# A change to a kernel

A Trainium2 kernel in raw Bass. Each change is traced through the code before it is run; then its result is given, and at the end why.

## The inputs

From the reference program:

~~~python
kernel_name = 'mk_gnn_resnorm_d2_gnn_r16_8ba629'
~~~

The reference program's inputs, by name, type and shape:

~~~text
x: float32 [6250, 64]
src: int32 [200000]
dst: int32 [200000]
edge_attr_16: float32 [200000, 16]
L0_gnn_W_l1: float32 [128, 64]
L0_gnn_b_l1: float32 [128]
L0_gnn_W_r1: float32 [128, 64]
L0_gnn_W_l2: float32 [64, 128]
L0_gnn_b_l2: float32 [64]
L0_gnn_W_r2: float32 [64, 128]
L1_gnn_W0: float32 [64, 144]
L1_gnn_b0: float32 [64]
L1_gnn_W1: float32 [64, 144]
L1_gnn_b1: float32 [64]
L1_gnn_W2: float32 [64, 144]
L1_gnn_b2: float32 [64]
L1_gnn_g0: float32 [64]
L1_gnn_be0: float32 [64]
L1_gnn_g1: float32 [64]
L1_gnn_be1: float32 [64]
~~~

## The kernel

This version passes the check below. Parts that the changes do not touch are left out, as marked.

~~~python
import math
from contextlib import ExitStack
import concourse.bass as bass
from concourse import mybir
N = 6250
E = 200000
NT = 49
NP = NT * 128
D = 8
NW = 782
W1 = D * NT
SW = 256
NST = 25
LASTW = NW * D - 24 * SW
TAIL = N - 48 * 128
LO = 2048.0
CS = 1 / 8
EPS = 1e-5
SLOTS = []
for _w in range(NW):
    _n = E * (math.sqrt(min((_w + 1) * D, N) / N) - math.sqrt(_w * D / N))
    SLOTS.append(math.ceil((_n + 5 * math.sqrt(_n)) / 128))
FIRST = [sum(SLOTS[:w]) for w in range(NW + 1)]
NS = FIRST[NW]
TS = -(-NS // 128)
NSP = TS * 128
BAND = {}
for _w in range(NW):
    _mu = [E * (math.sqrt(min(_w * D + i, N) / N) - math.sqrt(_w * D / N)) for i in range(D + 1)]
    for _j in range(SLOTS[_w]):
        _in = [i for i in range(D) if _mu[i + 1] + 5 * math.sqrt(_mu[i + 1]) > 128 * _j
               and _mu[i] - 5 * math.sqrt(_mu[i]) < 128 * (_j + 1)]
        BAND[FIRST[_w] + _j] = (min(_in), max(_in) + 1) if _j else (0, D)
BS = 16
QUEUE = [[], []]
PLACE = {}
for _w in range(NW):
    for _k in range(FIRST[_w], FIRST[_w + 1]):
        _q = int(_k > FIRST[_w])
        PLACE[_k] = (_q, len(QUEUE[_q]))
        QUEUE[_q].append(_k)
# ... lines 42 to 47 stand in the diff
NR = E // RW
GS = 64
NG = -(-NS // GS)
RB = 3
NB = 13
f32, f16, f8, i32, u8, u16 = mybir.dt.float32, mybir.dt.float16, mybir.dt.float8e4, mybir.dt.int32, mybir.dt.uint8, mybir.dt.uint16
ALU = mybir.AluOpType
ACT = mybir.ActivationFunctionType
AX = mybir.AxisListType
def stage_width(s):
    return SW if s < NST - 1 else LASTW
def blk(b):
    return 512 if b < NB - 1 else LASTW
def scratch(x):
    return x[:].rearrange("p a b -> p (a b)").bitcast(f32).rearrange("p (a b) -> p a b", b=64)
def gnn(nc, ins, out):
    ctx = ExitStack()
    with ctx:
        def sb(name, shape, dt=f32):
            return ctx.enter_context(nc.sbuf_tensor(name, shape, dt))
        def sem(name):
            return ctx.enter_context(nc.semaphore(name))
        m = {
            "adj": nc.dram_tensor("adj", [NST, 128, NT * SW], f8, kind="Internal").ap(),
            "ea_sum": nc.dram_tensor("ea_sum", [33, NP], f32, kind="Internal").ap(),
            "edges": nc.dram_tensor("edges", [EP], i32, kind="Internal").ap(),
            "ends": nc.dram_tensor("ends", [NR], i32, kind="Internal").ap(),
# ... lines 75 to 81 stand in the diff
            "ident": sb("ident", [128, 128]),
            "sel": sb("sel", [128, 128]),
            "istk": sb("istk", [128, 64]),
            "scl": sb("scl", [128, 4]),
            "wl1": sb("wl1", [128, 128]),
            "wr1": sb("wr1", [64, 128]),
            "w2": sb("w2", [128, 128]),
            "b1": sb("b1", [128, 1]),
            "b2": sb("b2", [128, 64]),
            "ws": [sb(f"ws{i}", [128, 64]) for i in range(3)],
            "wc": [sb(f"wc{i}", [97, 64]) for i in range(3)],
            "gb": sb("gb", [64, 4]),
            "flag": sb("flag", [1, 2], i32),
            "s_w": sem("s_w"),
        }
        build(nc, ins, m)
        layers(nc, ins, m, out)
def build(nc, ins, m):
    ctx = ExitStack()
    with ctx:
        def sb(name, shape, dt=f32):
            return ctx.enter_context(nc.sbuf_tensor(name, shape, dt))
        def ps(name, shape, dt=f32):
            return ctx.enter_context(nc.psum_tensor(name, shape, dt))
        def sem(name):
            return ctx.enter_context(nc.semaphore(name))
        keyT = sb("keyT", [128, NSP], f16)
        loT = sb("loT", [128, NSP], f16)
        dstT = sb("dstT", [128, NSP], f16)
        iotak = sb("iotak", [128, W1, 4], f16)
        over = sb("over", [128, NW // 2])
        startr = sb("startr", [1, NW], i32)
        PW = [ps(f"PW{i}", [128, 2, 512]) for i in range(3)]
        PA = [ps(f"PA{i}", [33, 512]) for i in range(2)]
        prepare(nc, ins, m, keyT, loT, dstT, iotak, startr, PW, PA)
        NARROW = max(b - a for a, b in (BAND[k] for k in QUEUE[1])) * NT
        oh_key = [[sb("ohk0", [128, BS // 4, W1, 4], f16)[:],
                   m["Xop"][1][:].rearrange("p a b -> p (a b)").rearrange("p (g v s) -> p g v s", v=W1, s=4)],
                  [sb(f"ohn{i}", [128, BS // 4, NARROW, 4], f16)[:] for i in range(2)]]
        oh_lo = sb("oh_lo", [128, 4, BS // 4, 128, 4], f16)
        oh_dst = sb("oh_dst", [128, 4, BS // 4, D, 4], f16)
        eaf = sb("eaf", [128, 3, GS, 16])
        ead = sb("ead", [128, 2, GS, 16])
        ea16 = sb("ea16", [128, 3, GS, 33], f16)
        stage = sb("stage", [128, 2, NT * SW], f8)
        eas = sb("eas", [33, 2, SW])
        big = sb("big", [128, 2 * NST + 1])
        bits = sb("bits", [128, NT * SW // 8], u16)
        junk = sb("junk", [128, NT * SW // 4], f8)
# ... lines 131 to 144 left out
        s_st = [sem(f"s_st{i}") for i in range(2)]
# ... lines 146 to 149 left out
        for w in range(NW):
            k = FIRST[w]
            while k < FIRST[w + 1]:
                g = k // GS
                e = min(FIRST[w + 1], (g + 1) * GS)
# ... lines 155 to 157 left out
        def load(eng, who, g, sems):
            if g >= 3:
                eng.wait_ge(s_cv, g - 2)
            for w, a, e in pieces[who][g]:
                v = eng.value_load(startr[0:1, w:w + 1], min_val=0, max_val=E)
                n = e - a
                src = ins["ea"][bass.ds(v + 128 * (a - FIRST[w]), 128 * n), :]
                eng.dma_start(eaf[:, g % 3, a - g * GS:e - g * GS, :],
                              src.rearrange("(j e) f -> e j f", e=128)).then_inc(sems[g % 3], 16)
        def last_pair(st):
            return min(16 * st + 16, NW // 2)
# ... lines 169 to 174 left out
        def _(g_):
# ... lines 176 to 178 left out
            for g in range(NG):
# ... lines 180 to 185 left out
                nc.gpsimd.tensor_tensor(ead[:, g % 2, 0:n, :], eaf[:, g % 3, 0:n, :], ea16[:, g % 3, 0:n, 0:16],
                                        ALU.subtract).then_inc(s_df, 1)
        @block.vector
        def _(v):
            nc.vector.memset(bits[:], 0).then_inc(s_bits, 1)
            def search(st):
                v.wait_ge(s_wev, last_pair(st))
                n = NT * stage_width(st) // 4
# ... lines 194 to 199 left out
            for i, (k, q, b) in enumerate(BATCHES):
                while FIRST[2 * last_pair(st)] + 4 * BS <= k:
                    search(st)
                    st += 1
                slots = QUEUE[q][b * BS:(b + 1) * BS]
                if b >= 2:
                    v.wait_ge(s_pe, QUEUE[q][(b - 1) * BS - 1] + 1)
                r = 2 * q + b % 2
                c = COL[q] + b * BS
                width = max(e - a for a, e in (BAND[s] for s in slots)) * NT
                for n, table, out in ((128, loT, oh_lo[:, r]), (D, dstT, oh_dst[:, r]),
                                      (width, keyT, oh_key[q][b % 2][:, :, 0:width, :])):
                    shape = [128, BS // 4, n, 4]
                    last = nc.vector.tensor_tensor(
                        out, iotak[:, 0:n, :].rearrange("p (o v) s -> p o v s", o=1).broadcast_to(shape),
                        table[:, c:c + BS].rearrange("p (g o s) -> p g o s", o=1, s=4).broadcast_to(shape),
                        ALU.is_equal)
                last.then_inc(s_oh, 1)
            v.wait_ge(s_wev, NW // 2)
            nc.vector.tensor_reduce(orr[:, 0:1], over[:], AX.X, ALU.add).then_inc(s_fv, 1)
# ... lines 220 to 222 left out
            nc.vector.tensor_single_scalar(bits[:], bits[:], 0x4040, ALU.bitwise_and).then_inc(s_fv, 1)
# ... lines 224 to 227 left out
            nc.vector.tensor_reduce(orr[:, 1:2], big[:], AX.X, ALU.add).then_inc(s_fv, 1)
            v.wait_ge(s_fp, 1)
            nc.vector.tensor_single_scalar(fl[:, 0:1], PW[0][0:1, 0, 0:1], E * CS, ALU.is_equal)
            nc.vector.tensor_single_scalar(fl[:, 1:2], PW[0][0:1, 1, 0:1], CS / 2, ALU.is_lt).then_inc(s_fv, 1)
# ... lines 232 to 234 left out
            nc.vector.tensor_single_scalar(m["flag"][:, 0:1], fl[:, 2:3], 0.5, ALU.is_lt)
        @block.tensor
        def _(pe):
            ready = 0
            for w in range(NW):
# ... lines 240 to 244 left out
                for k in range(FIRST[w], FIRST[w + 1]):
# ... lines 246 to 248 left out
                    kind, i = PLACE[k]
                    b, x, s = i // BS, i % BS // 4, i % 4
                    if TURN[kind, b] >= ready:
                        ready = TURN[kind, b] + 1
                        pe.wait_ge(s_oh, ready)
                    r = 2 * kind + b % 2
                    lo, hi = BAND[k]
                    start, stop = k == FIRST[w], k == FIRST[w + 1] - 1
                    nc.tensor.matmul(PW[q % 3][:, w % 2, lo * NT:hi * NT], oh_lo[:, r, x, :, s],
                                     oh_key[kind][b % 2][:, x, 0:(hi - lo) * NT, s], start=start, stop=stop)
                    c = w % 32 * D
                    nc.tensor.matmul(PA[st % 2][:, c:c + D], ea16[:, g % 3, k - g * GS, :], oh_dst[:, r, x, :, s],
                                     start=start, stop=stop).then_inc(s_pe, 1)
            pe.wait_ge(s_fv, 4)
            nc.tensor.matmul(PW[0][0:1, 0, 0:1], orr[:, 0:1], m["scl"][:, 3:4], start=True, stop=True)
            nc.tensor.matmul(PW[0][0:1, 1, 0:1], orr[:, 1:2], m["scl"][:, 3:4], start=True, stop=True).then_inc(s_fp, 1)
        @block.scalar
        def _(act):
            waiting = []
            def high(g):
# ... lines 269 to 274 left out
                nc.scalar.copy(ea16[:, g % 3, 0:n, 0:16], eaf[:, g % 3, 0:n, :]).then_inc(s_hi, 1)
# ... lines 276 to 282 left out
            def search(st, i):
                n = NT * stage_width(st) // 4
                if st or i:
                    act.wait_ge(s_big, 2 * st + i)
                nc.scalar.activation(junk[:, 0:n], stage[:, st % 2, n * i:n * (i + 1)], ACT.Relu, bias=-15.0 * CS, saturate=False,
                                     accum_out=big[:, 2 * st + i:2 * st + i + 1]).then_inc(s_big, 1)
            act.wait_ge(s_one, 1)
            g = 0
            for q in range(NW // 2):
                while g < NG and GS * (g - 1) < FIRST[2 * q + 2]:
                    high(g)
                    g += 1
                st, o = q // 16, q % 16 * 16
                n = stage_width(st)
                act.wait_ge(s_pe, FIRST[2 * q + 2])
                if o == 0 and st >= 2:
                    act.wait_ge(s_st[st % 2], 16 * (st // 2))
                    act.wait_ge(s_bits, 2 * (st - 1) + 1)
                view = stage[:, st % 2, 0:NT * n].rearrange("p (h d) -> p h d", h=NT)
                nc.scalar.activation(
                    view[:, :, o:o + 16].rearrange("p h (b d) -> p h b d", b=2),
                    PW[q % 3][:, :, 0:W1].rearrange("p b (d h) -> p h b d", h=NT), ACT.Copy, scale=CS,
                    accum_out=over[:, q:q + 1], saturate=False).then_inc(s_wev, 1)
                low()
                if st and q % 16 in (1, 4):
                    act.wait_ge(s_wev, 16 * st)
                    search(st - 1, q % 16 // 4)
                if q + 1 == last_pair(st):
                    if st >= 2:
                        act.wait_ge(s_eo[st % 2], 16 * (st // 2))
                    nc.scalar.copy(eas[:, st % 2, 0:n], PA[st % 2][:, 0:n]).then_inc(s_eas, 1)
                    act.wait_ge(s_wev, q + 1)
                    act.dma_start(m["adj"][st, :, 0:NT * n].bitcast(u8), stage[:, st % 2, 0:NT * n].bitcast(u8)).then_inc(s_st[st % 2], 16)
                    act.wait_ge(s_eas, st + 1)
                    act.dma_start(m["ea_sum"][:, st * SW:st * SW + n], eas[:, st % 2, 0:n]).then_inc(s_eo[st % 2], 16)
            act.wait_ge(s_wev, NW // 2)
            search(NST - 1, 0)
            search(NST - 1, 1)
            for i in range(2):
                act.wait_ge(s_st[i], 16 * (13 - i))
                act.wait_ge(s_eo[i], 16 * (13 - i))
def prepare(nc, ins, m, keyT, loT, dstT, iotak, startr, PW, PA):
    ctx = ExitStack()
    with ctx:
        def sb(name, shape, dt=f32):
            return ctx.enter_context(nc.sbuf_tensor(name, shape, dt))
# ... lines 329 to 348 stand in the diff
        s_in = sem("s_in")
        s_ends = sem("s_ends")
        s_er = sem("s_er")
# ... lines 352 to 390 stand in the diff
        @block.scalar
        def _(act):
            act.dma_start(m["ident"][:], ins["c_id"]).then_inc(s_wl, 16)
            act.dma_start(m["R"][:], ins["x"].rearrange("(t p) f -> p t f", p=128)).then_inc(s_x, 16)
            act.dma_start(iotak[:], ins["c_iotak"].rearrange("p (a b) -> p a b", b=4)).then_inc(s_wl, 16)
            for key in ("sel", "istk", "scl", "wl1", "wr1", "w2", "b1", "gb"):
                act.dma_start(m[key][:], ins["c_" + key]).then_inc(s_wl, 16)
            act.dma_start(m["b2"][:], ins["c_b2"].broadcast_to([128, 64])).then_inc(s_wl, 16)
            for i in range(3):
                act.dma_start(m["ws"][i][:], ins[f"c_ws{i}"]).then_inc(s_wl, 16)
                act.dma_start(m["wc"][i][:], ins[f"c_wc{i}"]).then_inc(s_wl, 16)
            for i in range(13):
# ... lines 403 to 423 stand in the diff
            s_own = sem("s_own")
            def own(instr):
# ... lines 426 to 472 stand in the diff
            pe.wait_ge(s_wl, 16 * 17)
            for i in range(13):
                n = min(4, NT - 4 * i)
                if i >= 2:
                    pe.wait_ge(s_xc, i - 1)
                for t in range(n):
# ... lines 479 to 492 stand in the diff
        def sb(name, shape, dt=f32):
            return ctx.enter_context(nc.sbuf_tensor(name, shape, dt))
        def ps(name, shape, dt=f32):
            return ctx.enter_context(nc.psum_tensor(name, shape, dt))
        def sem(name):
            return ctx.enter_context(nc.semaphore(name))
        t = {
            "Ares": sb("Ares", [128, RB, 2, NT * SW], f8),
            "Aring": sb("Aring", [128, 2, 2, NT * SW], f8),
            "S": sb("S", [128, 2, 512]),
            "rc": sb("rc", [128, 2, 512]),
            "cnt": sb("cnt", [16, NW * D // 16]),
            "hT": sb("hT", [128, 2, 512]),
            "dd": sb("dd", [128, 2, 4, 64]),
            "sq": sb("sq", [128, 2, 4, 64]),
            "st": sb("st_", [128, 2, 4, 4]),
            "bst": sb("bst", [64, NB, 6]),
            "bag": sb("bag", [64, 8]),
            "PM": [ps(f"PM{i}", [128, 512]) for i in range(2)],
            "PC": ps("PC", [128, 512]),
            "PH": [ps(f"PH{i}", [128, 512]) for i in range(2)],
            "PG": [ps(f"PG{i}", [128, 4, 128]) for i in range(2)],
            "PB": ps("PB", [64, 512]),
            "gi": sb("gi", [128, 1], i32),
            "gd": sb("gd", [128, 1], i32),
            "gf": sb("gf", [128, 1]),
            "msg": sb("msg", [128, 64]),
            "s_ar": [[sem(f"s_ar{i}_{h}") for h in range(2)] for i in range(2)],
            "s_res": [sem(f"s_res{i}") for i in range(RB)],
            "s_mm": sem("s_mm"),
            "s_cd": sem("s_cd"),
        }
        sets = [{}, {}, {}]
        def pick(k):
# ... lines 527 to 531 left out
        general(nc, ins, m, t, -1, pick(2))
        setup(nc, ins, m, t, sem, lambda: list(sets[2].values()))
        for p in range(5):
            general(nc, ins, m, t, p, pick(2))
# ... lines 536 to 538 left out
def general(nc, ins, m, t, p, sem):
    gi, gd, gf, msg = (t[k] for k in ("gi", "gd", "gf", "msg"))
    goh, gio = t["hT"][:, 0, :], t["hT"][:, 1, :]
    rows = 17 if p < 0 else 64
    flat = [x[0:rows, :] for x in t["PM"]] + [t["PC"][0:rows, :]] + [x[0:rows, :] for x in t["PH"]]
    flat += [x[0:rows].rearrange("p a b -> p (a b)") for x in t["PG"]]
# ... lines 545 to 555 left out
    s_e = sem("e")
# ... lines 557 to 561 left out
    with nc.Block() as block:
        @block.sync
        def _(sp):
            v = sp.value_load(m["flag"][0:1, 0:1], min_val=0, max_val=1)
            with sp.If(v == 1):
                sp.dma_start(gio, ins["c_iotaf"]).then_inc(s_y0, 16)
# ... lines 568 to 570 left out
                for half in halves:
                    with sp.Fori(0, nch) as c:
                        sp.wait_ge(s_free, 1).then_inc(s_free, -1)
                        e = bass.ds(c * 128, 128)
                        sp.dma_start(gi[:], ins["src"][e].rearrange("(p o) -> p o", o=1)).then_inc(s_idx, 16)
                        sp.dma_start(gd[:], ins["dst"][e].rearrange("(p o) -> p o", o=1)).then_inc(s_idx, 16)
                        if p < 0:
                            sp.dma_start(msg[:, 0:16], ins["ea"][e, :]).then_inc(s_idx, 16)
                    for b in half:
                        sp.wait_ge(s_e, b + 1)
# ... lines 581 to 592 left out
        def _(g):
            v = g.value_load(m["flag"][0:1, 0:1], min_val=0, max_val=1)
            with g.If(v == 1):
                if p >= 1:
                    g.wait_ge(s_yd, 16)
                src = ins["x"] if p <= 0 else m["y_d"]
                for half in halves:
                    with g.Fori(0, nch):
# ... lines 601 to 603 left out
                        else:
                            g.wait_ge(s_idx, 32).then_inc(s_idx, -32)
                            nc.gpsimd.indirect_dma_start(
                                out=msg[:], out_offset=None, in_=src,
                                in_offset=bass.IndirectOffsetOnAxis(ap=gi[:, 0:1], axis=0)).then_inc(s_gat, 16)
# ... lines 609 to 613 left out
        def _(v):
            f = v.value_load(m["flag"][0:1, 0:1], min_val=0, max_val=1)
            with v.If(f == 1):
                if p >= 1:
                    X = m["Xop"][p % 2]
                    nc.vector.scalar_tensor_tensor(scratch(m["Xop"][(p + 1) % 2]), X[:, :, 64:128], 1 / LO,
                                                   X[:, :, 0:64], ALU.mult, ALU.add).then_inc(s_y, 1)
# ... lines 621 to 624 left out
                for h, half in enumerate(halves):
# ... lines 626 to 628 left out
                    with v.Fori(0, nch):
# ... lines 630 to 632 left out
                        for b in half:
                            v.wait_ge(s_go, 1).then_inc(s_go, -1)
                            nc.vector.tensor_scalar(goh, gio, gf[:, 0:1], -512.0 * b, ALU.subtract,
                                                    ALU.is_equal).then_inc(s_oh, 1)
# ... lines 637 to 642 left out
                    for i, b in enumerate(half):
# ... lines 644 to 646 left out
                        if p in (0, 1):
# ... lines 648 to 653 left out
                            nc.vector.tensor_tensor(goh[0:64, 0:n], flat[i][:, 0:n], w, ALU.mult).then_inc(s_k, 1)
                            v.wait_ge(s_k, 4 + 3 * b)
                            v.sem_inc(s_e, 1)
                        elif p >= 2:
                            nc.vector.tensor_tensor(goh[0:64, 0:n], flat[i][:, 0:n],
                                                    m["F"][0:64, b * 512:b * 512 + n], ALU.add).then_inc(s_e, 1)
                        else:
                            nc.vector.tensor_copy(goh[0:rows, 0:n], flat[i][:, 0:n]).then_inc(s_e, 1)
# ... lines 662 to 665 left out
        def _(pe):
            v = pe.value_load(m["flag"][0:1, 0:1], min_val=0, max_val=1)
            with pe.If(v == 1):
                pe.wait_ge(s_k, 1)
                for h, half in enumerate(halves):
                    if h:
                        pe.wait_ge(s_zz, 2)
                    for i, b in enumerate(half):
                        last = nc.tensor.matmul(flat[i], msg[:, 0:rows], goh, start=True, stop=False)
                    last.then_inc(s_k2, 1)
                    with pe.Fori(0, nch):
                        for i, b in enumerate(half):
                            pe.wait_ge(s_oh, 1).then_inc(s_oh, -1)
                            nc.tensor.matmul(flat[i], msg[:, 0:rows], goh, start=False,
                                             stop=False).then_inc(s_go, 1)
                    pe.wait_ge(s_zz, 2 * h + 1)
                    for i, b in enumerate(half):
                        last = nc.tensor.matmul(flat[i], msg[:, 0:rows], goh, start=False, stop=True)
                    last.then_inc(s_z, 1)
# ... lines 685 to 691 left out
def setup(nc, ins, m, t, sem, past):
# ... lines 693 to 699 left out
    with nc.Block() as block:
# ... lines 701 to 706 left out
        def _(sp):
            sp.dma_start(t["cnt"][:], m["ea_sum"][32, 0:NW * D].rearrange("(p c) -> p c", p=16)).then_inc(s_cl, 16)
            sp.dma_start(m["F"][64:97, 0:NW * D], m["ea_sum"][:, 0:NW * D]).then_inc(s_ea, 16)
# ... lines 710 to 715 left out
        def _(v):
# ... lines 717 to 721 left out
            nc.vector.tensor_single_scalar(t["cnt"][:], t["cnt"][:], 1 / CS, ALU.mult).then_inc(s_cr, 1)
            nc.vector.tensor_tensor(m["R"][:], m["R"][:],
                                    m["b2"][:].rearrange("p (o f) -> p o f", o=1).broadcast_to([128, NT, 64]),
                                    ALU.add)
            v.wait_ge(m["s_w"], 16 * 17)
            nc.vector.tensor_scalar(m["wl1"][:], m["wl1"][:], m["scl"][:, 0:1], None, ALU.mult)
            for i in range(3):
                nc.vector.tensor_scalar(m["ws"][i][:], m["ws"][i][:], m["scl"][:, 0:1], None, ALU.mult)
                nc.vector.tensor_scalar(m["wc"][i][:], m["wc"][i][:], m["scl"][0:97, 1:2], None,
                                        ALU.mult).then_inc(s_sc, 1)
        @block.tensor
        def _(pe):
            pe.wait_ge(s_sc, 3)
            for i in range(3):
                last = nc.tensor.matmul(t["PB"][:, i:i + 1], m["wc"][i][64:97, :], m["scl"][64:97, 2:3], start=True,
                                        stop=True)
            last.then_inc(s_bp, 1)
        @block.scalar
        def _(act):
            act.wait_ge(s_bp, 1)
            nc.scalar.copy(t["bag"][:, 4:7], t["PB"][:, 0:3])
def propagate(nc, m, t, p, sem, out, past):
    F, R, Xop, Xnew = m["F"], m["R"], m["Xop"][p % 2], m["Xop"][(p + 1) % 2]
    S, rc, hT, dd, sq, stt = (t[k] for k in ("S", "rc", "hT", "dd", "sq", "st"))
    PM, PC, PH, PG = t["PM"], t["PC"], t["PH"], t["PG"]
    conv = p - 2
    s_c = [sem("c0"), sem("c1")]
    s_r = sem("r")
    s_S = sem("S")
# ... lines 751 to 757 left out
    s_v = sem("v")
# ... lines 759 to 761 left out
    s_t = sem("t")
# ... lines 763 to 771 left out
    with nc.Block() as block:
        @block.sync
        def _(sp):
            def factors(b):
# ... lines 776 to 779 left out
                rows = 128 if p <= 1 else 64
                sp.dma_start(rc[0:rows, b % 2, 0:n], src.broadcast_to([rows, n])).then_inc(s_c[b % 2], 16)
# ... lines 782 to 794 left out
            for b in range(RB, NB):
# ... lines 796 to 802 left out
                for h in range(2 if nxt < NB - 1 else 1):
                    n = stage_width(2 * nxt + h)
                    sp.dma_start(t["Aring"][:, i, h, 0:NT * n], m["adj"][2 * nxt + h, :, 0:NT * n]).then_inc(
# ... lines 806 to 837 left out
        def _(pe):
            def main(b):
# ... lines 840 to 853 left out
                for h in range(NT):
                    if b < NB - 1:
                        rhs = a.rearrange("p s (h d) -> p s h d", h=NT)[:, :, h, :]
                        o = PM[b % 2][:, 0:n].rearrange("p (s d) -> p s d", s=2)
                    else:
                        rhs = a[:, 0, 0:NT * n].rearrange("p (h d) -> p h d", h=NT)[:, h, :]
                        o = PM[b % 2][:, 0:n]
                    last = nc.tensor.matmul(o, Xop[:, h, :], rhs, start=h == 0, stop=h == NT - 1)
                last.then_inc(t["s_mm"], 1)
            def post(b):
# ... lines 864 to 873 left out
                elif p == 1:
                    if b >= 2:
                        pe.wait_ge(s_v, b - 1)
                    q, P = tiles(b)
                    for j in range(q):
                        last = nc.tensor.matmul(PG[b % 2][0:P, j, 0:64], S[:, b % 2, j * 128:j * 128 + P],
                                                m["istk"][:], start=True, stop=True)
                    last.then_inc(s_g, 1)
# ... lines 882 to 887 left out
            def post2(b):
                n, P = tiles(b)
                if p == 0:
# ... lines 891 to 893 left out
                    for j in range(n):
                        last = nc.tensor.matmul(PG[b % 2][0:P, j, :], hT[:, b % 2, j * 128:j * 128 + P],
                                                m["w2"][:], start=True, stop=True)
                    last.then_inc(s_g, 1)
                elif p == 1:
# ... lines 899 to 901 left out
                    for j in range(n):
                        last = nc.tensor.transpose(t["PB"][:, j * 128:j * 128 + P], R[0:P, 4 * b + j, :],
                                                   m["ident"][0:P, 0:P])
                    last.then_inc(s_t, 1)
                elif p == 4:
                    pe.wait_ge(s_hr, b + 1)
                    if b >= 2:
                        pe.wait_ge(s_v, b - 1)
                    for j in range(n):
                        last = nc.tensor.transpose(PG[b % 2][0:P, j, 0:64],
                                                   F[0:64, b * 512 + j * 128:b * 512 + j * 128 + P],
                                                   m["ident"][0:64, 0:64])
                    last.then_inc(s_g, 1)
# ... lines 915 to 922 left out
        def _(v):
            k = [0]
            s_own = sem("own")
            def own(instr):
                k[0] += 1
                instr.then_inc(s_own, 1)
                v.wait_ge(s_own, k[0])
            def norm(b, P, n, final):
                x = R[0:P, 4 * b:4 * b + n, :]
                d, q, s = dd[0:P, b % 2, 0:n, :], sq[0:P, b % 2, 0:n, :], stt[0:P, b % 2]
                def wide(a):
                    return a.rearrange("p (n o) -> p n o", o=1).broadcast_to([P, n, 64])
                own(nc.vector.tensor_reduce(s[:, 0, 0:n], x, AX.X, ALU.add))
                own(nc.vector.tensor_single_scalar(s[:, 1, 0:n], s[:, 0, 0:n], -1.0 / 64, ALU.mult))
                if final and b >= 2:
                    v.wait_ge(s_o[b % 2], 16 * (b // 2))
                own(nc.vector.tensor_tensor(d, x, wide(s[:, 1, 0:n]), ALU.add))
                own(nc.vector.tensor_tensor(q, d, d, ALU.mult))
                nc.vector.tensor_reduce(s[:, 2, 0:n], q, AX.X, ALU.add).then_inc(s_a, 1)
                v.wait_ge(s_a2, b + 1)
                own(nc.vector.reciprocal(s[:, 1, 0:n], s[:, 3, 0:n]))
                return nc.vector.tensor_tensor(d if final else x, d, wide(s[:, 1, 0:n]), ALU.mult)
            def sums(b):
# ... lines 946 to 949 left out
                v.wait_ge(s_c[b % 2], 16 * (b // 2 + 1))
                if p <= 1:
                    nc.vector.tensor_tensor(S[:, b % 2, 0:n], PM[b % 2][:, 0:n], rc[:, b % 2, 0:n],
                                            ALU.mult).then_inc(s_S, 1)
                    v.wait_ge(s_S, b + 1)
                    v.sem_inc(s_r, 1)
                else:
                    nc.vector.tensor_single_scalar(S[64:128, b % 2, 0:n], PM[b % 2][64:128, 0:n], 1 / CS, ALU.mult)
                    nc.vector.scalar_tensor_tensor(S[0:64, b % 2, 0:n], PM[b % 2][0:64, 0:n], 1 / CS,
                                                   F[0:64, c:c + n], ALU.mult, ALU.add).then_inc(s_S, 1)
                    v.wait_ge(s_S, b + 1)
                    nc.vector.scalar_tensor_tensor(F[0:64, c:c + n], rc[0:64, b % 2, 0:n], 1.0, F[0:64, c:c + n],
                                                   ALU.add, ALU.mult).then_inc(s_r, 1)
            def rest(b):
                n, P = tiles(b)
                c = slice(4 * b, 4 * b + n)
                pg = PG[b % 2][0:P, 0:n]
                def split(x):
                    own(nc.vector.tensor_copy(Xnew[0:P, c, 0:64], x))
                    low = sq[0:P, b % 2, 0:n, :]
                    own(nc.vector.tensor_tensor(low, x, Xnew[0:P, c, 0:64], ALU.subtract))
                    nc.vector.tensor_single_scalar(Xnew[0:P, c, 64:128], low, LO, ALU.mult)
                if p == 0:
                    v.wait_ge(s_g, b + 1)
                    nc.vector.tensor_tensor(R[0:P, c, :], pg[:, :, 64:128], R[0:P, c, :], ALU.add)
                    split(pg[:, :, 0:64])
                    v.sem_inc(s_gd, 1)
                elif p == 1:
                    v.wait_ge(s_g, b + 1)
                    nc.vector.tensor_tensor(R[0:P, c, :], pg[:, :, 0:64], R[0:P, c, :], ALU.add).then_inc(s_v, 1)
                    v.wait_ge(s_v, b + 1)
# ... lines 981 to 983 left out
                elif p in (2, 3):
                    v.wait_ge(s_hr, b + 1)
                    w = blk(b) if b < NB - 1 else TAIL
                    nc.vector.bn_stats(t["bst"][:, b, :], F[0:64, b * 512:b * 512 + w]).then_inc(s_v, 1)
                else:
                    v.wait_ge(s_g, b + 1)
                    nc.vector.tensor_tensor(R[0:P, c, :], pg[:, :, 0:64], R[0:P, c, :], ALU.add).then_inc(s_v, 1)
                    v.wait_ge(s_v, b + 1)
# ... lines 992 to 998 left out
            if p in (2, 3):
                bag, l = t["bag"], p - 2
                v.wait_ge(s_v, NB)
                own(nc.vector.bn_aggr(bag[:, 0:2], t["bst"][:]))
                nc.vector.tensor_single_scalar(bag[:, 2:3], bag[:, 1:2], EPS, ALU.add).then_inc(s_a, 1)
                v.wait_ge(s_a2, 1)
                own(nc.vector.reciprocal(bag[:, 2:3], bag[:, 3:4]))
                own(nc.vector.tensor_tensor(bag[:, 2:3], bag[:, 2:3], m["gb"][:, 2 * l:2 * l + 1], ALU.mult))
                own(nc.vector.tensor_tensor(bag[:, 1:2], bag[:, 0:1], bag[:, 2:3], ALU.mult))
                nc.vector.tensor_tensor(bag[:, 3:4], m["gb"][:, 2 * l + 1:2 * l + 2], bag[:, 1:2], ALU.subtract)
# ... lines 1009 to 1012 left out
        def copy_back(act, b):
            act.wait_ge(s_t, b + 1)
            nc.scalar.copy(F[0:64, b * 512:b * 512 + blk(b)], t["PB"][:, 0:blk(b)]).then_inc(s_te, 1)
# ... lines 1016 to 1048 left out
def normalise(nc, m, t, p, sem):
    F, Xop, low, bag = m["F"], m["Xop"][(p + 1) % 2], t["sq"], t["bag"]
    s_a = sem("na")
    s_t = sem("nt")
    s_y = sem("ny")
    s_v = sem("nv")
# ... lines 1055 to 1057 left out
    with nc.Block() as block:
        @block.scalar
        def _(act):
            for b in range(NB + 2):
# ... lines 1062 to 1065 left out
                if b >= 2:
                    n, P = tiles(b - 2)
                    act.wait_ge(s_v, b - 1)
# ... lines 1069 to 1071 left out
        def _(pe):
            for b in range(NB):
                n, P = tiles(b)
                pe.wait_ge(s_a, b + 1)
                if b >= 2:
                    pe.wait_ge(s_v, b - 1)
                for j in range(n):
                    last = nc.tensor.transpose(t["PG"][b % 2][0:P, j, 0:64],
                                               F[0:64, b * 512 + j * 128:b * 512 + j * 128 + P],
                                               m["ident"][0:64, 0:64])
                last.then_inc(s_t, 1)
        @block.vector
        def _(v):
            for b in range(NB):
                n, P = tiles(b)
                c = slice(4 * b, 4 * b + n)
                x = t["PG"][b % 2][0:P, 0:n, 0:64]
                v.wait_ge(s_t, b + 1)
                nc.vector.tensor_copy(Xop[0:P, c, 0:64], x).then_inc(s_y, 1)
                v.wait_ge(s_y, b + 1)
                if b >= 2:
                    v.wait_ge(s_l, b - 1)
                nc.vector.tensor_tensor(low[0:P, b % 2, 0:n, :], x, Xop[0:P, c, 0:64], ALU.subtract).then_inc(s_v, 1)
def kernel(**inputs):
    import numpy as np
    import concourse.bacc as bacc
    from concourse.bass_utils import run_bass_kernel_spmd
    a = {k: np.asarray(v) for k, v in inputs.items()}
    arr = {
        "src": np.pad(a["src"], (0, EP - E)),
        "dst": np.pad(a["dst"], (0, EP - E), constant_values=2 * N),
        "ea": np.pad(a["edge_attr_16"], ((0, EP - E), (0, 0))),
        "x": np.pad(a["x"], ((0, NP - N), (0, 0))),
        "c_wl1": np.concatenate([a["L0_gnn_W_l1"].T] * 2, 0),
        "c_wr1": a["L0_gnn_W_r1"].T,
        "c_w2": np.concatenate([a["L0_gnn_W_l2"].T, a["L0_gnn_W_r2"].T], 1),
        "c_b1": a["L0_gnn_b_l1"][:, None],
        "c_b2": a["L0_gnn_b_l2"][None, :],
        "c_gb": np.stack([a["L1_gnn_g0"], a["L1_gnn_be0"], a["L1_gnn_g1"], a["L1_gnn_be1"]], 1),
    }
    for i in range(3):
        w, b = a[f"L1_gnn_W{i}"], a[f"L1_gnn_b{i}"]
        arr[f"c_ws{i}"] = np.concatenate([w[:, 64:128].T] * 2, 0)
        arr[f"c_wc{i}"] = np.concatenate([w[:, 0:64].T, w[:, 128:144].T, w[:, 128:144].T, b[None, :]], 0)
# ... lines 1116 to 1124 stand in the diff
    arr["c_id"] = eye
    sel = np.zeros((128, 128), np.float32)
    sel[96] = 1
    arr["c_sel"] = sel
    arr["c_istk"] = np.concatenate([eye[:64, :64], eye[:64, :64] / np.float32(LO)], 0)
    scl = np.ones((128, 4), np.float32)
    scl[64:, 0] = 1 / LO
    scl[80:96, 1] = 1 / LO
    scl[0:33, 2] = 0
    scl[32, 2] = 1
    scl[64:80, 2] = 1
    scl[80:96, 2] = 0
    scl[96, 2] = 1
    arr["c_scl"] = scl
    nc = bacc.Bacc("TRN2", target_bir_lowering=False, num_devices=1)
    arrays, ins = {}, {}
    for name, v in arr.items():
        v = np.ascontiguousarray(v)
        arrays["in_" + name] = v
        ins[name] = nc.dram_tensor("in_" + name, v.shape, mybir.dt.from_np(v.dtype), kind="ExternalInput").ap()
    out = nc.dram_tensor("out", [N, 64], f32, kind="ExternalOutput").ap()
    gnn(nc, ins, out)
    r = run_bass_kernel_spmd(nc, [arrays], core_ids=[0])
    return r.results[0]["out"]
~~~

## The check

Each version is built for the chip and then run in the instruction-level simulator with its race detector on. The run must end, and the outputs must be finite and agree with the reference within bounds. A version can fail by a data race, a semaphore race, a deadlock, NaN or inf, wrong values, a read of memory that it has not written, or a refusal by the build. The simulator fills memory that was never written with NaN and refuses most reads of bytes that still belong to an earlier tile.

## Change 1, to the kernel above

~~~diff
--- before.py
+++ after.py
@@ -42,6 +42,13 @@
 COL = [0, -(-NW // BS) * BS]
 BATCHES = sorted((QUEUE[_q][_b], _q, _b // BS) for _q in range(2) for _b in range(0, len(QUEUE[_q]), BS))
 TURN = {(_q, _b): _i for _i, (_k, _q, _b) in enumerate(BATCHES)}
+WT = -(-NW // 128)
+WIN = [0] * NSP
+for _q in range(2):
+    for _i, _k in enumerate(QUEUE[_q]):
+        WIN[COL[_q] + _i] = next(w for w in range(NW) if FIRST[w] <= _k < FIRST[w + 1])
+XT = NW // 128
+SPREAD = [(t, kt) for t in range(XT, TS) for kt in sorted({w // 128 for w in WIN[t * 128:(t + 1) * 128]})]
 assert COL[1] + -(-len(QUEUE[1]) // BS) * BS <= TS * 128
 EP = -(-(E + 128 * max(SLOTS)) // 128) * 128
 RW = 250
@@ -75,7 +82,7 @@
             "y_d": nc.dram_tensor("y_d", [NP, 64], f32, kind="Internal").ap(),
             "agg": nc.dram_tensor("agg", [64, NB * 512], f32, kind="Internal").ap(),
             "rc_d": nc.dram_tensor("rc_d", [NW * D], f32, kind="Internal").ap(),
-            "starts": nc.dram_tensor("starts", [NSP], i32, kind="Internal").ap(),
+            "starts": nc.dram_tensor("starts", [WT * 128], i32, kind="Internal").ap(),
             "F": sb("F", [97, NP]),
             "Xop": [sb(f"Xop{i}", [128, NT, 128], f16) for i in range(2)],
             "R": sb("R", [128, NT, 64]),
@@ -329,20 +336,26 @@
         def sem(name):
             return ctx.enter_context(nc.semaphore(name))
         C = EP // 128
+        GRP = [(t0, min(4, TS - t0)) for t0 in range(0, TS, 4)]
         sn = sb("sn", [128, C], i32)
         dn = sb("dn", [128, C], i32)
         pk = dn
         ends = sb("ends_sb", [128, NR], i32)
+        cww = sb("cww", [128, WT])
         cw = sb("cw", [128, TS])
         coff = sb("coff", [128, TS])
         ckb = sb("ckb", [128, TS])
+        cp = sb("cp", [128, 1])
+        win = sb("win", [128, NSP], f16)
+        M = sb("M", [128, len(SPREAD), 128])
         jk = sb("jk", [128, 2, NR], f16)
-        L = sb("L", [128, TS])
-        Li = sb("Li", [128, TS], i32)
-        G = sb("G", [128, TS, RW], i32)
-        c2 = sb("c2", [128, TS])
-        st = sb("st", [128, TS])
+        L = sb("L", [128, WT])
+        Li = sb("Li", [128, WT], i32)
+        G = sb("G", [128, WT, RW], i32)
+        c2 = sb("c2", [128, WT])
+        st = sb("st", [128, WT])
         sti = sb("sti", [128, TS], i32)
+        wsti = sb("wsti", [128, WT], i32)
         rows = sb("rows", [128, TS, 128], i32)
         ti = sb("ti", [128, 3, TS, 128], i32)
         nat = sb("nat", [128, 3, TS, 128])
@@ -352,39 +365,44 @@
         s_c = sem("s_c")
         s_pk = sem("s_pk")
         s_pkd = sem("s_pkd")
-        s_v = sem("s_v")
         s_L = sem("s_L")
         s_G = sem("s_G")
         s_sti = sem("s_sti")
         s_std = sem("s_std")
         s_str = sem("s_str")
-        s_rows = sem("s_rows")
-        s_nat = sem("s_nat")
-        s_tp = sem("s_tp")
-        s_tc = sem("s_tc")
+        s_rows = [sem(f"s_rows{i}") for i in range(len(GRP))]
+        s_win = sem("s_win")
+        s_M = sem("s_M")
+        s_st = sem("s_st")
+        s_sp = sem("s_sp")
+        s_d = sem("s_d")
+        s_n = [sem(f"s_n{a}") for a in range(3)]
+        s_t = [sem(f"s_t{a}") for a in range(3)]
+        s_e = [sem(f"s_e{a}") for a in range(3)]
         s_tx = sem("s_tx")
         s_xc = sem("s_xc")
         s_x = sem("s_x")
         s_wl = m["s_w"]
-        order = [(a, t0, min(4, TS - t0)) for a in range(3) for t0 in range(0, TS, 4)]
         block = ctx.enter_context(nc.Block())
         @block.sync
         def _(sp):
             with nc.allow_non_contiguous_dma(reason="a number a row"):
                 sp.dma_start(m["ends"].rearrange("(a o) -> a o", o=1),
                              ins["dst"][0:E].rearrange("(a b) -> a b", b=RW)[:, RW - 1:RW]).then_inc(s_ends, 16)
+            sp.dma_start(win[:], ins["c_win"].broadcast_to([128, NSP])).then_inc(s_win, 16)
+            sp.dma_start(cp[:], ins["c_p"]).then_inc(s_win, 16)
+            sp.dma_start(cww[:], ins["c_ww"]).then_inc(s_win, 16)
+            sp.wait_ge(s_ends, 16)
+            sp.dma_start(ends[:], m["ends"].rearrange("(o a) -> o a", o=1).broadcast_to([128, NR])).then_inc(s_er, 16)
             sp.dma_start(sn[:], ins["src"].rearrange("(p c) -> p c", p=128)).then_inc(s_in, 16)
             sp.dma_start(dn[:], ins["dst"].rearrange("(p c) -> p c", p=128)).then_inc(s_in, 16)
-            sp.dma_start(cw[:], ins["c_w"]).then_inc(s_c, 16)
-            sp.dma_start(coff[:], ins["c_off"]).then_inc(s_c, 16)
-            sp.dma_start(ckb[:], ins["c_kb"]).then_inc(s_c, 16)
-            sp.wait_ge(s_ends, 16)
-            sp.dma_start(ends[:], m["ends"].rearrange("(o a) -> o a", o=1).broadcast_to([128, NR])).then_inc(s_er, 16)
+            for a, name in ((cw, "c_w"), (coff, "c_off"), (ckb, "c_kb")):
+                sp.dma_start(a[:], ins[name]).then_inc(s_c, 16)
             sp.wait_ge(s_pk, 1)
             sp.dma_start(m["edges"].rearrange("(p c) -> p c", p=128), pk[:]).then_inc(s_pkd, 16)
-            sp.wait_ge(s_sti, 1)
+            sp.wait_ge(s_st, 1)
             with nc.allow_non_contiguous_dma(reason="small table"):
-                sp.dma_start(m["starts"].rearrange("(t p) -> p t", p=128), sti[:]).then_inc(s_std, 16)
+                sp.dma_start(m["starts"].rearrange("(t p) -> p t", p=128), wsti[:]).then_inc(s_std, 16)
             sp.wait_ge(s_std, 16)
             sp.dma_start(startr[:], m["starts"][0:NW].rearrange("(o a) -> o a", o=1)).then_inc(s_str, 16)
             sp.wait_ge(s_str, 16)
@@ -403,21 +421,27 @@
                 n = min(4, NT - 4 * i)
                 act.wait_ge(s_tx, i + 1)
                 nc.scalar.copy(m["F"][0:64, i * 512:i * 512 + n * 128], PW[i % 2][0:64, 0, 0:n * 128]).then_inc(s_xc, 1)
-            act.wait_ge(s_v, 2)
-            nc.scalar.copy(nat[:, 1], ti[:, 1]).then_inc(s_nat, 1)
+            for i, (t0, n) in enumerate(GRP):
+                act.wait_ge(s_d, i + 1)
+                nc.scalar.copy(nat[:, 1, t0:t0 + n], ti[:, 1, t0:t0 + n]).then_inc(s_n[1], 1)
+                act.wait_ge(s_t[1], i + 1)
+                nc.scalar.copy(loT[:, t0 * 128:(t0 + n) * 128], PW[1][:, 1, 0:n * 128]).then_inc(s_e[1], 1)
         @block.gpsimd
         def _(g):
-            g.wait_ge(s_L, 1)
-            for t in range(TS):
+            for t in range(WT):
+                g.wait_ge(s_L, t + 1)
                 nc.gpsimd.indirect_dma_start(
                     out=G[:, t, :], out_offset=None, in_=ins["dst"][0:E].rearrange("(a b) -> a b", b=RW),
                     in_offset=bass.IndirectOffsetOnAxis(ap=Li[:, t:t + 1], axis=0)).then_inc(s_G, 16)
             g.wait_ge(s_sti, 1)
             g.wait_ge(s_pkd, 16)
-            for t in range(TS):
-                nc.gpsimd.indirect_dma_start(
-                    out=rows[:, t, :], out_offset=None, in_=m["edges"].rearrange("(n o) -> n o", o=1),
-                    in_offset=bass.IndirectOffsetOnAxis(ap=sti[:, t:t + 1], axis=0)).then_inc(s_rows, 16)
+            for i, (t0, n) in enumerate(GRP):
+                for t in range(t0, t0 + n):
+                    if t == XT:
+                        g.wait_ge(s_sti, 2)
+                    nc.gpsimd.indirect_dma_start(
+                        out=rows[:, t, :], out_offset=None, in_=m["edges"].rearrange("(n o) -> n o", o=1),
+                        in_offset=bass.IndirectOffsetOnAxis(ap=sti[:, t:t + 1], axis=0)).then_inc(s_rows[i], 16)
         @block.vector
         def _(v):
             k = [0]
@@ -426,47 +450,57 @@
                 k[0] += 1
                 instr.then_inc(s_own, 1)
                 v.wait_ge(s_own, k[0])
+            v.wait_ge(s_win, 48)
+            for i, (t, kt) in enumerate(SPREAD):
+                last = nc.vector.tensor_scalar(M[:, i, :], win[:, t * 128:(t + 1) * 128], cp[:, 0:1], 128.0 * kt,
+                                               ALU.subtract, ALU.is_equal)
+            last.then_inc(s_M, 1)
+            v.wait_ge(s_er, 16)
+            for t in range(WT):
+                own(nc.vector.tensor_scalar(jk[:, t % 2, :], ends[:], cww[:, t:t + 1], None, ALU.is_lt, ALU.add,
+                                            accum_out=L[:, t:t + 1]))
+                own(nc.vector.tensor_single_scalar(L[:, t:t + 1], L[:, t:t + 1], float(NR - 1), ALU.min))
+                nc.vector.tensor_copy(Li[:, t:t + 1], L[:, t:t + 1]).then_inc(s_L, 1)
             v.wait_ge(s_in, 32)
             own(nc.vector.tensor_single_scalar(pk[:], dn[:], 13, ALU.logical_shift_left))
             nc.vector.tensor_tensor(pk[:], pk[:], sn[:], ALU.bitwise_or).then_inc(s_pk, 1)
-            v.wait_ge(s_c, 48)
-            v.wait_ge(s_er, 16)
-            for t in range(TS):
-                own(nc.vector.tensor_scalar(jk[:, t % 2, :], ends[:], cw[:, t:t + 1], None, ALU.is_lt, ALU.add,
-                                            accum_out=L[:, t:t + 1]))
-            own(nc.vector.tensor_single_scalar(L[:], L[:], float(NR - 1), ALU.min))
-            nc.vector.tensor_copy(Li[:], L[:]).then_inc(s_L, 1)
-            own(nc.vector.scalar_tensor_tensor(st[:], L[:], float(RW), coff[:], ALU.mult, ALU.add))
             v.wait_ge(s_x, 16)
             X, rest = m["Xop"][0], scratch(m["Xop"][1])
             own(nc.vector.tensor_copy(X[:, :, 0:64], m["R"][:]))
             own(nc.vector.tensor_tensor(rest, m["R"][:], X[:, :, 0:64], ALU.subtract))
             own(nc.vector.tensor_single_scalar(X[:, :, 64:128], rest, LO, ALU.mult))
-            v.wait_ge(s_G, 16 * TS)
-            for t in range(TS):
-                own(nc.vector.tensor_scalar(jk[:, t % 2, 0:RW], G[:, t, :], cw[:, t:t + 1], None, ALU.is_lt, ALU.add,
+            v.wait_ge(s_G, 16 * WT)
+            for t in range(WT):
+                own(nc.vector.tensor_scalar(jk[:, t % 2, 0:RW], G[:, t, :], cww[:, t:t + 1], None, ALU.is_lt, ALU.add,
                                             accum_out=c2[:, t:t + 1]))
-            nc.vector.tensor_tensor(sti[:], st[:], c2[:], ALU.add).then_inc(s_sti, 1)
-            v.wait_ge(s_rows, 16 * TS)
-            nc.vector.tensor_single_scalar(ti[:, 0], rows[:], 13, ALU.logical_shift_right).then_inc(s_v, 1)
-            nc.vector.tensor_single_scalar(ti[:, 1], rows[:], 127, ALU.bitwise_and).then_inc(s_v, 1)
-            nc.vector.tensor_scalar(ti[:, 2], rows[:], 7, 63, ALU.logical_shift_right, ALU.bitwise_and).then_inc(s_v, 1)
-            v.wait_ge(s_v, 1)
-            nc.vector.tensor_tensor(nat[:, 0], ti[:, 0],
-                                    cw[:].rearrange("p (t o) -> p t o", o=1).broadcast_to([128, TS, 128]),
-                                    ALU.subtract).then_inc(s_nat, 1)
-            own(nc.vector.tensor_tensor(nat[:, 2], ti[:, 0],
-                                        ckb[:].rearrange("p (t o) -> p t o", o=1).broadcast_to([128, TS, 128]),
-                                        ALU.subtract))
-            v.wait_ge(s_v, 3)
-            v.wait_ge(s_nat, 2)
-            nc.vector.scalar_tensor_tensor(nat[:, 2], nat[:, 2], float(NT), ti[:, 2], ALU.mult,
-                                           ALU.add).then_inc(s_nat, 1)
-            for i, (a, t0, n) in enumerate(order):
-                v.wait_ge(s_tp, i + 1)
-                dest = (dstT, loT, keyT)[a]
-                nc.vector.tensor_scalar(dest[:, t0 * 128:(t0 + n) * 128], PW[i % 2][:, 1, 0:n * 128], 1000.0, -1000.0,
-                                        ALU.min, ALU.max).then_inc(s_tc, 1)
+            nc.vector.scalar_tensor_tensor(st[:], L[:], float(RW), c2[:], ALU.mult, ALU.add).then_inc(s_st, 1)
+            v.wait_ge(s_st, 1)
+            nc.vector.tensor_copy(sti[:, 0:XT], st[:, 0:XT]).then_inc(s_sti, 1)
+            nc.vector.tensor_copy(wsti[:], st[:]).then_inc(s_st, 1)
+            v.wait_ge(s_c, 48)
+            v.wait_ge(s_sp, 1)
+            nc.vector.tensor_tensor(sti[:, XT:TS], PW[2][:, 0, XT:TS], coff[:, XT:TS], ALU.add).then_inc(s_sti, 1)
+            def evacuate(i):
+                t0, n = GRP[i]
+                for a, dest in ((0, dstT), (2, keyT)):
+                    v.wait_ge(s_t[a], i + 1)
+                    nc.vector.tensor_scalar(dest[:, t0 * 128:(t0 + n) * 128], PW[a][:, 1, 0:n * 128], 1000.0, -1000.0,
+                                            ALU.min, ALU.max).then_inc(s_e[a], 1)
+            for i, (t0, n) in enumerate(GRP):
+                r, ts = rows[:, t0:t0 + n], slice(t0, t0 + n)
+                def wide(a):
+                    return a[:, t0:t0 + n].rearrange("p (t o) -> p t o", o=1).broadcast_to([128, n, 128])
+                v.wait_ge(s_rows[i], 16 * n)
+                nc.vector.tensor_single_scalar(ti[:, 1, ts], r, 127, ALU.bitwise_and).then_inc(s_d, 1)
+                nc.vector.tensor_scalar(ti[:, 2, ts], r, 7, 63, ALU.logical_shift_right, ALU.bitwise_and)
+                own(nc.vector.tensor_single_scalar(ti[:, 0, ts], r, 13, ALU.logical_shift_right))
+                nc.vector.tensor_tensor(nat[:, 0, ts], ti[:, 0, ts], wide(cw), ALU.subtract).then_inc(s_n[0], 1)
+                own(nc.vector.tensor_tensor(nat[:, 2, ts], ti[:, 0, ts], wide(ckb), ALU.subtract))
+                nc.vector.scalar_tensor_tensor(nat[:, 2, ts], nat[:, 2, ts], float(NT), ti[:, 2, ts], ALU.mult,
+                                               ALU.add).then_inc(s_n[2], 1)
+                if i:
+                    evacuate(i - 1)
+            evacuate(len(GRP) - 1)
         @block.tensor
         def _(pe):
             pe.wait_ge(s_x, 16)
@@ -479,14 +513,22 @@
                     last = nc.tensor.transpose(PW[i % 2][0:64, 0, t * 128:(t + 1) * 128], m["R"][:, 4 * i + t, :],
                                                m["ident"][:])
                 last.then_inc(s_tx, 1)
-            for i, (a, t0, n) in enumerate(order):
-                pe.wait_ge(s_nat, 3 if a == 2 else 2)
-                if i >= 2:
-                    pe.wait_ge(s_tc, i - 1)
-                for t in range(n):
-                    last = nc.tensor.transpose(PW[i % 2][:, 1, t * 128:(t + 1) * 128], nat[:, a, t0 + t, :],
-                                               m["ident"][:])
-                last.then_inc(s_tp, 1)
+            pe.wait_ge(s_M, 1)
+            pe.wait_ge(s_st, 1)
+            for i, (t, kt) in enumerate(SPREAD):
+                last = nc.tensor.matmul(PW[2][:, 0, t:t + 1], M[:, i, :], st[:, kt:kt + 1],
+                                        start=i == 0 or SPREAD[i - 1][0] != t,
+                                        stop=i == len(SPREAD) - 1 or SPREAD[i + 1][0] != t)
+            last.then_inc(s_sp, 1)
+            for i, (t0, n) in enumerate(GRP):
+                for a in (1, 0, 2):
+                    pe.wait_ge(s_n[a], i + 1)
+                    if i:
+                        pe.wait_ge(s_e[a], i)
+                    for t in range(n):
+                        last = nc.tensor.transpose(PW[a][:, 1, t * 128:(t + 1) * 128], nat[:, a, t0 + t, :],
+                                                   m["ident"][:])
+                    last.then_inc(s_t[a], 1)
 def layers(nc, ins, m, out):
     ctx = ExitStack()
     with ctx:
@@ -1116,9 +1158,12 @@
     tab = np.zeros((3, NSP), np.float32)
     for q in range(2):
         for i, k in enumerate(QUEUE[q]):
-            w = np.searchsorted(FIRST, k, side="right") - 1
+            w = WIN[COL[q] + i]
             tab[:, COL[q] + i] = D * w, 128 * (k - FIRST[w]), D * w + BAND[k][0]
     arr["c_w"], arr["c_off"], arr["c_kb"] = tab.reshape(3, TS, 128).transpose(0, 2, 1)
+    arr["c_ww"] = (D * np.arange(WT * 128, dtype=np.float32)).reshape(WT, 128).T
+    arr["c_win"] = np.array(WIN, np.float16)[None, :]
+    arr["c_p"] = np.arange(128, dtype=np.float32)[:, None]
     arr["c_iotak"] = np.tile(np.repeat(np.arange(W1, dtype=np.float16), 4), (128, 1))
     arr["c_iotaf"] = np.tile(np.arange(512, dtype=np.float32), (128, 1))
     eye = np.eye(128, dtype=np.float32)
~~~

### Trace

1. The diff in order.
 - Constants: `WT`, `WIN`, `XT` and `SPREAD` are new.
 - DRAM `starts` shrinks to `WT * 128`.
 - `prepare` buffers: adds `cww`, `cp`, `win`, `M` and `wsti`; `L`, `Li`, `G`, `c2` and `st` are sized by `WT`.
 - Semaphores: `s_v`, `s_nat`, `s_tp`, `s_tc` go; `s_rows[i]`, `s_win`, `s_M`, `s_st`, `s_sp`, `s_d`, `s_n`, `s_t`, `s_e` come.
 - Sync: new loads, the starts store waits on `s_st` and reads `wsti`.
 - Scalar: `nat[:, 1]` and `loT` by group.
 - GpSimd: gathers with per-column `s_L`, and rows by group.
 - Vector: masks, search, spread, group loop.
 - Tensor: spread matmuls in `PW[2][:, 0]`, transposes in `PW[a][:, 1]`.
 - Host: tables `c_ww`, `c_win`, `c_p`.

2. Constants. NW = 782 gives WT = 7, XT = 6, COL[1] = 784. QUEUE[0] holds one slot per window, so `WIN[i]` = i for i < 782; positions 782 and 783 stay 0. Columns 0 to 5 of `sti` cover positions 0 to 767, where position equals window and the offset is 0, so `st[:, 0:XT]` is right directly. Tile 6 holds windows 768 to 781, two pads and the start of queue 1, so its kt values include 0 and 6. Pads use window 0 with offset 0, as the old zero table did.

3. Does the mask select the right start? `M[p, i, j]` is 1 when `win[j] - p == 128 * kt`; win is at most 781, exact in f16. The matmul gives, for output row j, the sum over p of M times `st[p, kt]`, which is `st` of window win[j]. A tile spanning several kt accumulates them, each column opened by `start` when t changes and closed before the next opens. The PSUM page of the Trainium skill says a first_mm clears bits over the bank and not data, so finished columns survive. Operands are fp32 in SBUF and PSUM; legal.

4. Windows 782 to 895 in column 6: `cww` reaches 7160. The count of ends is 800, clamped to NR-1 = 799, row 799 exists, and c2 = 250, so st = 200000. That is finite, so zero mask entries do no harm.

5. Search loop. Trip t=0: the count into `L[:, 0]` is waited through `own`, the min likewise, then the copy to `Li[:, 0]` raises `s_L` to 1. Trip 3 gives 4; trip 6 gives 7. GpSimd waits `s_L, t + 1` before gathering with `Li[:, t]`. `s_G` reaches 112, and Vector waits 16 * 7. `cww`, `cp` and `win` arrive under `s_win` 48, waited at the top; `ends` under `s_er`. All closed.

6. Start values on Vector:
 `nc.vector.scalar_tensor_tensor(st[:], ...).then_inc(s_st, 1)`, so s_st = 1 once `st` is written.
 `v.wait_ge(s_st, 1)`, then the copy to `sti[:, 0:XT]` raises s_sti to 1.
 `nc.vector.tensor_copy(wsti[:], st[:]).then_inc(s_st, 1)`, so s_st = 2 once `wsti` is written.
 Who reads each? Tensor has `pe.wait_ge(s_st, 1)` and reads `st`, which 1 covers.

7. Sync has `sp.wait_ge(s_st, 1)` and then the DMA of `wsti[:]` into `m["starts"]`. Is the `wsti` write finished at that value? The first increment belongs to `st`, so the wait passes with s_st = 1 while Vector still has the `sti` copy and then the `wsti` copy to run. Could another wait on Sync supply the order? Those before it are `s_ends` 16 and `s_pk` 1; `s_pk` comes from the pack instruction, far earlier on Vector. `s_sti`, which the old line waited on, is no longer waited by Sync. Nothing orders the DMA read of `wsti` after the Vector write. Engines run independently, and a DMA issued from SP starts once its wait passes. The pair is an unordered write and read of the same SBUF bytes.

8. What follows from it: if the DMA read early it would pick up unwritten words. Its latency of several hundred ns (the DMA page gives about 0.6 µs for first byte on HWDGE) makes it plausible that the Vector copies land first in simulated time. Then the values are right and only the missing order remains. The race exists on every schedule.

9. Remaining places. GpSimd row gathers: tiles 0 to 5 need `s_sti` 1 and tile 6, in group 1, adds `s_sti` 2, which follows `s_sp` and `sti[:, XT:TS]`. Different columns are written, so early gathers do not clash.

10. Group loop. i=0: `s_rows[0]` at 64, then `ti[:, 1]` raises s_d to 1 for Scalar; `nat[:, 0]` and `nat[:, 2]` raise s_n[0] and s_n[2]. Tensor takes a = 1, 0, 2 and raises s_t. i=1: Vector produces group 1, then `evacuate(0)` waits s_t[0] and s_t[2] at 1. Tensor at i=1 waits s_e[a] ≥ 1, supplied by Scalar for a=1 and by that evacuation. A middle i=2 repeats this, and the last group is drained by the call after the loop. No cycle. `ti[:, 2]` has no increment of its own, yet two `own` waits on later Vector instructions precede its reader, and the Trainium skill calls that queue strict FIFO.

11. PSUM. `PW[2][:, 0]` and `PW[2][:, 1]` are separate banks, so the Vector read of the spread result does not meet the transposes. The x transposes use bank 0 of PW[0] and PW[1], and the group transposes bank 1.

12. Space, about: M has some 21 entries of 512 B, win about 4.9 KB, and G loses about 12 KB. The prepare phase comes to about 200,000 bytes against about 212,800; it fits by more than 5 KiB.

13. Weighing. The only fault found is step 7: Sync's wait for 1 is met by the `st` instruction while the DMA reads `wsti`, whose write is the second increment. It is certain on every schedule for a race detector. An unwritten read or wrong starts are possible second forms. The forecast is a reported data race on `wsti`.

Verdict before the run: it fails with a data race (chance of passing: 3 in 100).

### Result

The version failed with a data race.

~~~text
RaceCondition: Single-core race (core 0)
WRITE(wsti) without proper synchronization with prior op READ(wsti) that updates s_std to 16, but this WRITE only waited on s_std >= 0. The prior op is SDMA packets on HWDGE queue of SP (qSPDynamicHW) engines 0,1,2,3,4,5,6,7,8,9,10,11,12,13,14,15 (#11 on engine 0).
Prior Instruction I-66 :  SP DMACopy wait:S[s_st]>=1 out=[dt.int32@starts_set:[[1, 128], [128, 7], [1, 1]]] in=[dt.int32@wsti_set:[[7, 128], [1, 7], [1, 1]]] queue=qSPDynamicHW mode=Copy oob_is_err=True cce_op=AluOpType.bypass single_packet=False ant_dge_precooked=True  update:S[s_std]+=16
Current Instruction I-315 : DVE TensorCopy out=[dt.int32@wsti_set:[[7, 128], [1, 7]]] in=[dt.float32@st_set:[[7, 128], [1, 7]]]  update:S[s_st]++1
~~~

## Trying a fix

Step 7 found this fault. I-66, the SP copy out of `wsti`, waits only for `s_st` >= 1, which the `st` instruction supplies; I-315, the DVE write of `wsti`, brings the second increment. The repair is for Sync to wait for 2.

~~~diff
--- before.py
+++ after.py
@@ -401,5 +401,5 @@
             sp.wait_ge(s_pk, 1)
             sp.dma_start(m["edges"].rearrange("(p c) -> p c", p=128), pk[:]).then_inc(s_pkd, 16)
-            sp.wait_ge(s_st, 1)
+            sp.wait_ge(s_st, 2)
             with nc.allow_non_contiguous_dma(reason="small table"):
                 sp.dma_start(m["starts"].rearrange("(t p) -> p t", p=128), wsti[:]).then_inc(s_std, 16)
~~~

With the wait at 2, both increments of `s_st` are counted and the DMA read follows the `wsti` copy. Vector raises the second before it waits on `s_sp`, so no cycle arises. Tensor may keep its wait for 1, because the second increment is issued after Vector's own wait for the first. No space changes. The remaining risk is a fault in the spread matmuls or the group loop that this race hid; the trace found none. Chance of passing: 90 in 100.

The patched version passed the check.

The run confirms the cure: with `s_st` at 2 counted, the DMA read follows the `wsti` copy, and the whole check passes (simulator only; the patched version was not run on a chip). The order added is what the read needs, and the only overlap given up is the racing one. Tensor's wait for 1 reads only `st` and needs no mending. The hunk was the sole edit, so the run tested it alone.

## Why change 1 failed

The deciding rule comes from the code and the Trainium skill's architecture overview: engines run in parallel and only semaphores order them. A wait orders a reader after the increments that it counts, and not after later ones. Before the change the store read `sti` and waited for `s_sti` at 1, whose one increment sat on the write of `sti`. A chip could be harmed: the DMA may fetch old bytes, `startr` takes them through `starts`, and they choose the edge rows loaded. How often a chip would lose that race is not run.

The trace in hindsight. The forecast was right, by the real cause. Step 7 decided it.

Step 8 leaned the wrong way in "makes it plausible that the Vector copies land first in simulated time": the message names the DMA read as the prior op and the `wsti` write as current. Its 0.6 µs is a first-byte figure and orders nothing.

The numbers 784, 7160, 200000 and 112 recount correctly. The space total in step 12 was not formed on the page; both versions built. The patched version, which differs only in this wait, settles the doubts over `M`, tile 6 and the group loop for the simulator only. Step 13 named no second certain fault, and the run showed none.

To carry over. When one semaphore counts several writes, a consumer needs an awaited value that can be reached only after the increment of the instruction that writes the buffer it reads, or of a later compute instruction of the same engine, unless another wait or an explicit drain already orders the two.
